# A change to a kernel

A Trainium2 kernel in raw Bass. Each change is traced through the code before it is run; then its result is given, and at the end why.

## The inputs

From the reference program:

~~~python
kernel_name = 'mk_gps_d1_gnn_r8_11a605'
~~~

The reference program's inputs, by name, type and shape:

~~~text
x: float32 [6250, 256]
src: int32 [106250]
dst: int32 [106250]
edge_attr_3: float32 [106250, 3]
L0_gnn_W: float32 [256, 256]
L0_gnn_a_src: float32 [8, 32]
L0_gnn_a_dst: float32 [8, 32]
L0_gnn_edge_W: float32 [256, 3]
L0_gnn_edge_b: float32 [256]
L0_gnn_bias: float32 [256]
L0_mix_W_qkv: float32 [256, 768]
L0_mix_b_qkv: float32 [768]
L0_mix_W_out: float32 [256, 256]
L0_mix_b_out: float32 [256]
L0_ffn_Wr: float32 [256, 8]
L0_ffn_br: float32 [8]
L0_ffn_ln_g: float32 [8, 256]
L0_ffn_ln_b: float32 [8, 256]
L0_ffn_W1: float32 [8, 256, 1024]
L0_ffn_b1: float32 [8, 1024]
L0_ffn_W2: float32 [8, 1024, 256]
L0_ffn_b2: float32 [8, 256]
~~~

## The kernel

This version passes the check below. Parts that the changes do not touch are left out, as marked.

~~~python
from contextlib import ExitStack
import numpy as np
import concourse.bass as bass
from concourse import mybir
F32 = mybir.dt.float32
I32 = mybir.dt.int32
BF16 = mybir.dt.bfloat16
ALU = mybir.AluOpType
ACT = mybir.ActivationFunctionType
AX = mybir.AxisListType
P = 128
N = 6250
C = 256
NT = -(-N // P)
NP = NT * P
LAST = N - (NT - 1) * P
HEADS, HD = 8, 32
E = 106250
EG = -(-E // P)
EP = EG * P
ROW = C + 2 * HEADS
REC = 32
CAP = 36
GS = 4
GMAX = CAP // GS
FRONT = 4
SO = 8
DC = 64
NC = 7
X = 8
FH = 1024
FT = 256
XCAP = -(-NP // FT) + 1
FMAX = (2 * NP - X) // FT + X
XW = C + 4
TR, OLD, MEET = 4, 24, 39
QR, AR, RB = 6, 14, 7
BIG = 1e30
LN_EPS = 1e-5
MASK = -4e30
FLOOR = 1e29
class Chain:
    def __init__(self, eng, sem, per=0):
        self.eng, self.sem, self.per, self.base, self.k = eng, sem, per, 0, 0
    def tile(self, t):
        self.base, self.k = t * self.per, 0
    def end(self):
        assert self.k == self.per, self.k
    def step(self, ins):
        ins.then_inc(self.sem, 1)
        self.k += 1
    def wait(self):
        self.eng.wait_ge(self.sem, self.base + self.k)
    def lag(self, n):
        self.eng.wait_ge(self.sem, self.base + self.k - n)
    def run(self, ins):
        self.step(ins)
        self.wait()
def after(eng, sem, value):
    if not isinstance(value, int) or value > 0:
        eng.wait_ge(sem, value)
def gate(eng, sem, value, passed):
    after(eng, sem, value)
    eng.sem_inc(passed, 1)
def by_parity(eng, g, body):
    with eng.If(g % 2 == 0):
        body(0)
    with eng.Else():
        body(1)
def loop(eng, start, end):
    return eng.bass.Fori(start, end, engines=bass.OrderedEngineSet([eng.engine]), head_slot={eng.engine: 0})
def steps(eng, n, step, ring=2):
    for t in range(ring):
        step(t, t)
    groups = (n - 1) // ring
    with loop(eng, 1, groups) as i:
        for b in range(ring):
            step(ring * i + b, b)
    for t in range(ring * groups, n):
        step(t, t % ring)
def bc(ap, axis, n):
    shape = list(ap.shape)
    shape.insert(axis, n)
    return ap.unsqueeze(axis).to_broadcast(shape)
def at_tile(buf, t):
    return buf[:, bass.ds(t, 1), :].rearrange("p a c -> p (a c)")
def places(v, ch, mm, onehot, scan, small, below, total, ones, classes, pad):
# ... lines 88 to 94 left out
    ch.run(v.tensor_copy(tot, total[:, 0:c]))
    if pad is not None:
        pad(tot)
    ch.run(v.tensor_tensor_scan(off, ones[:, 0:c], tot, 0.0, ALU.mult, ALU.add))
# ... lines 99 to 103 left out
def gps_kernel(nc, x, dst_i, src_i, attr, wqk_in, bqk_in, wvT_in, bv_in, wout_in, bout_in, gbias_in, whT_in,
               wh_in, asd_in, erow_in, wr_in, br_in, lng_in, lnb_in, w1, b1_in, w2, b2_in,
               ident_in, tri_in, sel_in, iota_in, node_in, out):
    table = nc.dram_tensor("table", [NP, ROW], F32).ap()
    recs = nc.dram_tensor("recs", [EP + FRONT, REC], BF16).ap()
    q2d = nc.dram_tensor("q2d", [NP, C], F32).ap()
    aggs = nc.dram_tensor("aggs", [NP, C], F32).ap()
    xnd = nc.dram_tensor("xnd", [NP, C], F32).ap()
    hperm = nc.dram_tensor("hperm", [NP, ROW], F32).ap()
    xs = nc.dram_tensor("xs", [X * XCAP * FT, XW], F32).ap()
    acc = nc.dram_tensor("acc", [NP + 2 * P, C], F32).ap()
    with ExitStack() as top:
        def sb(name, shape, dt=F32, ctx=top):
            return ctx.enter_context(nc.sbuf_tensor(name, shape, dt))
        def sem(name, ctx=top):
            return ctx.enter_context(nc.semaphore(name))
        def recycled(names, ctx):
            made = [nc.alloc_semaphore(name=name) for name in names]
            def clear():
                nc.clear_and_free_semaphores(made)
                nc.all_engine_barrier()
            ctx.callback(clear)
            return made
        psum = top.enter_context(nc.psum_tensor("psum", [P, 8 * 512], F32))
        bank = [psum[:, 512 * i:512 * i + 512] for i in range(8)]
# ... lines 129 to 151 left out
        with ExitStack() as ph:
# ... lines 153 to 167 left out
            with ExitStack() as hs:
                BL = EG // 3
                RG = EG // 3
# ... lines 171 to 229 left out
                XT = [bank[0][:, 0:C], bank[3][:, 0:C]]
                HP = [bank[1][:, 0:ROW], bank[2][:, 0:ROW]]
                MP = [bank[6][:, 0:C], bank[7][:, 0:C]]
                CASTS = {2: (0, 1), 4: (0, 2), 13: (1, 0), 15: (1, 1), 17: (1, 2), 24: (2, 0), 26: (2, 1), 28: (2, 2)}
                REPEATS = {6: (0, 1), 8: (0, 2), 19: (1, 1), 21: (1, 2), 30: (2, 1), 32: (2, 2)}
                BEFORE, TOTAL = bank[4][:, 64:64 + DC], bank[4][:, 128:128 + DC]
                with nc.Block() as block:
# ... lines 237 to 248 left out
                        def load_x(c):
                            full = min(NC * c + NC, NT - 1)
                            sp.dma_start(xm[:, NC * c:full, :],
                                         x[NC * c * P:full * P, :].rearrange("(t p) c -> p t c", p=P)).then_inc(ld_x[c], 16)
                            if full < NC * c + NC:
                                sp.wait_ge(pad_ready, 1)
                                sp.dma_start(xm[0:LAST, NT - 1, :], x[(NT - 1) * P:N, :]).then_inc(ld_x[c], 16)
# ... lines 256 to 286 left out
                        def place_rows(t, rows, done):
                            pool.indirect_dma_start(hperm, bass.IndirectOffsetOnAxis(ap=place_i[:, t:t + 1], axis=0),
                                                    rows, None).then_inc(done, 16)
# ... lines 290 to 344 left out
                        def following():
                            pe.wait_ge(first_ready, 1)
                            pe.matmul(bank[4][:, 0:NT], shift[:], first[:, 0:NT], start=True, stop=False)
                            pe.matmul(bank[4][:, 0:NT], wrap[:], first[:, 1:NT + 1], start=False, stop=True).then_inc(next_mm, 1)
                        def counts():
                            pe.wait_ge(cnt_ready, 1)
                            pe.matmul(BEFORE, tri[:], small[:, 0, :], start=True, stop=True, skip_group_check=True)
                            pe.matmul(TOTAL, ones[:], small[:, 0, :], start=True, stop=True,
                                      skip_group_check=True).then_inc(cnt_mm, 1)
                        def sorted_meta(c):
                            after(pe, vals_ready, 1)
                            pe.wait_ge(hot_ready, c + 1)
                            for t in range(NC * c, NC * c + NC):
                                mm = pe.matmul(bank[5][:, 0:3 * NT], hot_lo[:, t, :], vals[:, t, :, :].rearrange("p a e -> p (a e)"),
                                               start=(t == 0), stop=(t == NT - 1))
                            if c == NT // NC - 1:
                                mm.then_inc(meta_mm, 1)
# ... lines 362 to 370 left out
                    def _(act):
# ... lines 372 to 393 left out
                        def cast(k, j):
                            g = slice(RG * k, RG * k + RG)
                            if j:
                                act.wait_ge(att_rest, 2 * k + j)
                            elif k:
                                act.wait_ge(st_rec, 16 * k)
                                act.wait_ge(st_front, 16)
                            else:
                                act.wait_ge(ld_att, 32)
                            act.copy(rec[:, :, 3 * j:3 * j + 3], att[:, g, :]).then_inc(att_cast, 1)
                        def repeat(k, j):
                            act.wait_ge(att_cast, 3 * k + 3)
                            ch.step(act.copy(rec[:, :, 9 * j:9 * j + 9], rec[:, :, 0:9]))
                        def send(k):
                            ch.wait()
                            act.wait_ge(src_ready, k + 1)
                            if k == 0:
                                act.dma_start(recs[0:FRONT, :], rec[0:FRONT, 0, :]).then_inc(st_front, 16)
                            act.dma_start(recs_v[:, RG * k:RG * k + RG, :], rec[:]).then_inc(st_rec, 16)
                        def deviation(c):
                            ts = slice(NC * c, NC * c + NC)
                            act.wait_ge(var_ready, c + 1)
                            act.activation(sd[:, ts], mv[:, ts, 1], ACT.Sqrt, bias=eps[:, 0:1]).then_inc(sd_ready, 1)
# ... lines 417 to 435 left out
                    def _(v):
# ... lines 437 to 456 left out
                        def rest(k, j):
                            g = slice(RG * k, RG * k + RG)
                            v.wait_ge(att_cast, 3 * k + j + 1)
                            v.tensor_tensor(att[:, g, :], att[:, g, :], rec[:, :, 3 * j:3 * j + 3], ALU.subtract).then_inc(att_rest, 1)
                            if j:
                                v.tensor_copy(rec[:].bitcast(I32)[:, :, REC // 2 - 1], srci[:, g]).then_inc(src_ready, 1)
                        def stats(c):
                            ts = slice(NC * c, NC * c + NC)
                            v.wait_ge(ld_x[c], 32 if c == NT // NC - 1 else 16)
                            for t in range(NC * c, NC * c + NC):
                                ch.step(v.bn_stats(st[:, t - NC * c, :], xm[:, t, :]))
                            for t in range(NC * c, NC * c + NC):
                                ch.lag(NC - 1)
                                ch.step(v.bn_aggr(mv[:, t, :], st[:, t - NC * c, :]))
                            ch.wait()
                            v.sem_inc(var_ready, 1)
                        def norm(c):
                            ts = slice(NC * c, NC * c + NC)
                            v.wait_ge(sd_ready, c + 1)
                            ch.run(v.reciprocal(rs[:, ts], sd[:, ts]))
                            ch.run(v.scalar_tensor_tensor(out=off[:, ts], in0=mv[:, ts, 0], scalar=-1.0, in1=rs[:, ts],
                                                          op0=ALU.mult, op1=ALU.mult))
                            v.sem_inc(norm_ready, 1)
                        def blocks(c):
                            ts = slice(NC * c, NC * c + NC)
                            for t in range(NC * c, NC * c + NC):
                                ch.lag(3)
                                ch.step(v.tensor_scalar(below[:, t % 4, :], bnd[:], nodef[:, t:t + 1], None, ALU.is_lt, ALU.add,
                                                        accum_out=blk[:, t:t + 1]))
                            ch.wait()
                            ch.run(v.tensor_scalar(blk[:, ts], blk[:, ts], -1.0, 0.0, ALU.add, ALU.max))
                            ch.run(v.tensor_copy(blki[:, ts], blk[:, ts]))
                            v.sem_inc(blk_ready, 1)
# ... lines 490 to 583 left out
                        slots, groups, lead, run = (small[:, i, 0:NT] for i in (0, 1, 2, 3))
                        upto = small[:, 4, 0:NT]
                        gi = info[:, :, 0]
                        ch.run(v.tensor_scalar(slots, dmax[:], float(GS + 1), float(CAP), ALU.max, ALU.min))
# ... lines 588 to 604 left out
                        ch.run(v.tensor_tensor_scan(run, ones[:, 0:NT], groups, 0.0, ALU.mult, ALU.add))
                        ch.run(v.tensor_copy(upto[:, 0:1], run[:, NT - 1:NT]))
                        ch.run(v.tensor_scalar(run, run, upto[:, 0:1], -1.0, ALU.subtract, ALU.mult))
                        ch.run(v.tensor_copy(info[:, :, 5], run))
                        ch.run(v.tensor_scalar(groups, dmax[:], float(CAP), None, ALU.is_gt))
                        ch.run(v.tensor_reduce(run[:, 0:1], groups, AX.X, ALU.add))
                        ch.run(v.tensor_copy(over[:], run[:, 0:1]))
                        ch.step(v.memset(fetch[:, NT, :], 0))
                        ch.run(v.tensor_copy(upto, metas[:, :, 1]))
                        ch.run(v.tensor_tensor(upto, upto, lead, ALU.subtract))
                        ch.run(v.tensor_scalar(upto, upto, float(FRONT), float(E + FRONT), ALU.add, ALU.min))
                        ch.run(v.tensor_copy(fetch[:, 0:NT, 0], upto))
                        ch.run(v.tensor_tensor(upto, degs[:], lead, ALU.add))
                        slot = bc(iota[:, 0:CAP], 1, NT)
                        past = onehot[:, 0:NT * CAP].rearrange("p (t s) -> p t s", t=NT)
                        ch.step(v.tensor_tensor(mask[:], slot, bc(lead, 2, CAP), ALU.is_lt))
                        ch.run(v.tensor_tensor(past, slot, bc(upto, 2, CAP), ALU.is_ge))
                        ch.run(v.tensor_tensor(mask[:], mask[:], past, ALU.max))
                        ch.run(v.tensor_scalar(mask[:], mask[:], MASK, None, ALU.mult))
        with ExitStack() as ed:
            msave = sb("msave", [P, NT, HEADS], ctx=ed)
            lsave = sb("lsave", [P, NT, HEADS], ctx=ed)
            recb = sb("recb", [P, 2, CAP * REC], BF16, ctx=ed)
            recT = sb("recT", [P, 2, GMAX, P], BF16, ctx=ed)
            hbuf = sb("hbuf", [P, 2, CAP, ROW], ctx=ed)
            hd = sb("hd", [P, 2, ROW], ctx=ed)
            stg = sb("stg", [P, 2, 1], I32, ctx=ed)
            prod = sb("prod", [P, 2, GS, C], ctx=ed)
            msg = sb("msg", [P, 2, GS, C], ctx=ed)
            al = sb("al", [P, 2, (CAP + 1) * HEADS], ctx=ed)
            rl = sb("rl", [P, HEADS], ctx=ed)
            xrow = sb("xrow", [P, 2, C], ctx=ed)
            xTe = sb("xTe", [P, C], ctx=ed)
            ksq = sb("ksq", [P, C], ctx=ed)
            qsq = sb("qsq", [P, C], ctx=ed)
            kn = sb("kn", [P, C], ctx=ed)
            k4 = sb("k4", [P, C], ctx=ed)
            ksum = sb("ksum", [P, 1], ctx=ed)
            rk = sb("rk", [P, 2], ctx=ed)
            qsum = sb("qsum", [P, NT, 2], ctx=ed)
            qnorm = sb("qnorm", [P, 2, NT], ctx=ed)
            cols = sb("cols", [P, 8], ctx=ed)
            oo = sb("oo", [P, 2, C], ctx=ed)
            rec_i = recb[:].bitcast(I32).rearrange("p b (s r) -> p b s r", s=CAP)
            al4 = al[:].rearrange("p b (s h) -> p b s h", h=HEADS)
            pr = bank[6][:, 0:(CAP + 1) * HEADS]
            pr3 = pr.rearrange("p (s h) -> p s h", h=HEADS)
            def heads(ap):
                return ap.rearrange("p (h d) -> p h d", h=HEADS)
            with ExitStack() as eb:
                staged, rec_turned, rec_ready, z_ready, prod_done, red_done = (
                    sem(s, eb) for s in ("staged", "rec_turned", "rec_ready", "z_ready", "prod_done", "red_done"))
                al_ready, exp_ready, msg_ready, acc_done, hd_used, oo_ready, c_soft, hbuf_clear = (
                    sem(s, eb) for s in ("al_ready", "exp_ready", "msg_ready", "acc_done", "hd_used", "oo_ready",
                                         "c_soft", "hbuf_clear"))
                ld_xn = [sem(f"ld_xn{i}", eb) for i in range(2)]
                xt_mm, xte_ready, qk_mm, ksq_ready, q_ready, sq_done, rk_ready, kn_ready, k4_ready, g_mm, st_q, c_rk = (
                    sem("n_" + s, eb) for s in ("xt_mm", "xte_ready", "qk_mm", "ksq_ready", "q_ready", "sq_done", "rk_ready",
                                                "kn_ready", "k4_ready", "g_mm", "st_q", "c_rk"))
                zero_ready, ss_ready, rs_ready, gt_ready, kv_mm, c_end = (
                    sem("n_" + s, eb) for s in ("zero_ready", "ss_ready", "rs_ready", "gt_ready", "kv_mm", "c_end"))
                ld_rec = [sem(f"ld_rec{i}", eb) for i in range(2)]
                ld_h = [sem(f"ld_h{i}", eb) for i in range(2)]
                ld_hd = [sem(f"ld_hd{i}", eb) for i in range(2)]
                st_oo = [sem(f"st_oo{i}", eb) for i in range(2)]
                Z = [psum[:, 1024 * i:1024 * i + 1024].rearrange("p (s c) -> p s c", s=GS) for i in range(2)]
                RT = bank[4].bitcast(BF16)
                AC = bank[5]
                QK, GP, CP = bank[4], bank[7], bank[6][:, 300:304]
                def is_last(t):
                    return isinstance(t, int) and t == NT - 1
                def is_at(t, k):
                    return isinstance(t, int) and t == k
                def groups_of(eng, t):
                    return eng.value_load(info[0:1, bass.ds(t, 1), 0], min_val=2, max_val=GMAX)
                def groups_before(eng, t):
                    return eng.value_load(info[0:1, bass.ds(t, 1), 1], min_val=0, max_val=GMAX * NT)
                def rows_upto(eng, t):
                    return eng.value_load(info[0:1, bass.ds(t, 1), 2], min_val=16, max_val=16 * CAP * (NT // 2 + 1))
                with nc.Block() as block:
                    @block.sync
                    def _(sp):
                        def load(t, b):
                            sp.dma_start(xrow[:, b, :], xnd[bass.ds(t * P, P), :]).then_inc(ld_xn[b], 16)
                        def load_own(t, b):
                            sp.dma_start(hd[:, b, :], hperm[bass.ds(t * P, P), :]).then_inc(ld_hd[b], 16)
                        def store(t, b):
                            after(sp, oo_ready, t + 1)
                            sp.dma_start(aggs[bass.ds(t * P, P), :], oo[:, b, :]).then_inc(st_oo[b], 16)
                        def tile(t, b):
                            if not is_last(t):
                                after(sp, hd_used, t)
                                load_own(t + 1, 1 - b)
                            if not is_at(t, 0):
                                store(t - 1, 1 - b)
                            after(sp, q_ready, t + 1)
                            sp.dma_start(q2d[bass.ds(t * P, P), :], qsq[:]).then_inc(st_q, 16)
                            if not is_last(t):
                                after(sp, g_mm, t)
                                load(t + 1, 1 - b)
                        load_own(0, 0)
                        load(0, 0)
                        steps(sp, NT, tile)
                        store(NT - 1, (NT - 1) % 2)
                        sp.wait_ge(st_q, 16 * NT)
                        sp.wait_ge(st_oo[0], 16 * 25)
                        sp.wait_ge(st_oo[1], 16 * 24)
                    @block.gpsimd
                    def _(pool):
                        def fetch_tile(t, b):
                            pool.indirect_dma_start(recb[:, b, :], None, recs, bass.IndirectOffsetOnAxis(
                                ap=stg[:, b, :], axis=0)).then_inc(ld_rec[b], 16)
                        def gather(b, s):
                            pool.indirect_dma_start(hbuf[:, b, s, :], None, table, bass.IndirectOffsetOnAxis(
                                ap=rec_i[:, b, s, REC // 2 - 1:REC // 2], axis=0)).then_inc(ld_h[b], 16)
                        def tile(t, b):
                            n = groups_of(pool, t)
                            lead = pool.value_load(info[0:1, bass.ds(t, 1), 3], min_val=0, max_val=GS - 1)
                            older = None if isinstance(t, int) and t < 2 else groups_before(pool, t - 2)
                            if older is not None:
                                gate(pool, msg_ready, older + 2, passed)
                            gate(pool, ld_rec[b], 8 * (t - b) + 16, passed)
                            for s in range(GS - 1):
                                with pool.If(lead < s + 1):
                                    gather(b, s)
                            for s in range(GS - 1, 2 * GS):
                                gather(b, s)
                            if not is_last(t):
                                gate(pool, staged, t + 2, passed)
                                if not is_at(t, 0):
                                    gate(pool, ld_h[1 - b], rows_upto(pool, t - 1), passed)
                                    gate(pool, rec_turned, 2 * t, passed)
                                fetch_tile(t + 1, 1 - b)
                            if older is not None:
                                gate(pool, msg_ready, groups_before(pool, t - 1), passed)
                            def further(k):
                                with pool.If(n > k):
                                    for s in range(GS * k, GS * k + GS):
                                        gather(b, s)
                                    if k + 1 < GMAX:
                                        further(k + 1)
                            further(2)
                        gate(pool, staged, 1, passed)
                        fetch_tile(0, 0)
                        pool.wait_ge(hbuf_clear, 2)
                        steps(pool, NT, tile)
                    @block.tensor
                    def _(pe):
                        def turn(t, b):
                            after(pe, ld_rec[b], 8 * (t - b) + 16)
                            after(pe, rec_ready, 2 * t)
                            for k in range(GMAX - 1):
                                mm = pe.transpose(RT[:, P * k:P * k + P], recb[:, b, P * k:P * k + P], ident_bf[:])
                            mm.then_inc(rec_turned, 1)
                        def turn_last(t, b):
                            pe.transpose(RT[:, 0:P], recb[:, b, P * (GMAX - 1):P * GMAX], ident_bf[:]).then_inc(rec_turned, 1)
                            after(pe, rec_ready, 2 * t + 2)
                        def encode(b, k, before):
                            if before is not None or k > 1:
                                after(pe, prod_done, (0 if before is None else before) + max(k - 1, 0))
                            for q in range(2):
                                mm = pe.matmul(psum[:, 1024 * (k % 2) + 512 * q:1024 * (k % 2) + 512 * q + 512],
                                               recT[:, b, k, :],
                                               ew[:].rearrange("p s c -> p (s c)")[:, 512 * q:512 * q + 512],
                                               start=True, stop=True)
                            mm.then_inc(z_ready, 1)
                        def collect(b, k, before):
                            after(pe, msg_ready, before + k + 1)
                            for s in range(GS):
                                mm = pe.matmul(AC[:, 0:C], ident[:], msg[:, k % 2, s, :],
                                               start=(k == 0 and s == 0), stop=False, skip_group_check=True)
                            mm.then_inc(acc_done, 1)
                        def transposed(t, b):
                            after(pe, ld_xn[b], 8 * (t - b) + 16)
                            for o in range(2):
                                mm = pe.transpose(QK[:, P * o:P * o + P], xrow[:, b, P * o:P * o + P], ident[:])
                            mm.then_inc(xt_mm, 1)
                        def project(t):
                            after(pe, xte_ready, t + 1)
                            pe.matmul(QK[:], ones[0:1, :], bqk[0:1, :, :].rearrange("p a c -> p (a c)"), start=True, stop=False,
                                      skip_group_check=True)
                            for o in range(2):
                                mm = pe.matmul(QK[:], xTe[:, P * o:P * o + P], wqk[:, o, :, :].rearrange("p a c -> p (a c)"),
                                               start=False, stop=(o == 1), skip_group_check=True)
                            mm.then_inc(qk_mm, 1)
                        def sums(t, b, n):
                            after(pe, k4_ready, t + 1)
                            for o in range(2):
                                pe.matmul(GP[:, C * o:C * o + C], xrow[0:n, b, P * o:P * o + P], kn[0:n, :],
                                          start=False, stop=False, skip_group_check=True)
                                pe.matmul(CP[:, o:o + 1], kn[0:n, P * o:P * o + P], ones[0:n, 0:1],
                                          start=False, stop=False, skip_group_check=True)
                                mm = pe.matmul(CP[:, 2 + o:3 + o], k4[0:n, P * o:P * o + P], ones[0:n, 0:1],
                                               start=False, stop=False, skip_group_check=True)
                            mm.then_inc(g_mm, 1)
                        def tile(t, b):
                            n, before = groups_of(pe, t), 0 if is_at(t, 0) else groups_before(pe, t)
                            after(pe, sq_done, t)
                            if not is_last(t):
                                nn, upto = groups_of(pe, t + 1), groups_before(pe, t + 1)
                                turn(t + 1, 1 - b)
                                after(pe, rec_ready, 2 * t + 3)
                                for k in range(2):
                                    encode(1 - b, k, upto)
                                turn_last(t + 1, 1 - b)
                            transposed(t, b)
                            after(pe, oo_ready, t)
                            for k in range(2):
                                collect(b, k, before)
                            def further(k):
                                if is_last(t):
                                    with pe.If(n > k):
                                        collect(b, k, before)
                                        if k + 1 < GMAX:
                                            further(k + 1)
                                else:
                                    with pe.If(nn > k):
                                        encode(1 - b, k, upto)
                                        with pe.If(n > k):
                                            collect(b, k, before)
                                        if k + 1 < GMAX:
                                            further(k + 1)
                            if not is_last(t):
                                with pe.If(nn > 2):
                                    encode(1 - b, 2, upto)
                            project(t)
                            with pe.If(n > 2):
                                collect(b, 2, before)
                            further(3)
                            if not is_at(t, 0):
                                sums(t - 1, 1 - b, P)
                        pe.wait_ge(zero_ready, 1)
                        zeros = prod[:, 0, :, :].rearrange("p s c -> p (s c)")
                        pe.matmul(GP[:], zeros[:, 0:P], zeros[:, 0:2 * C], start=True, stop=False, skip_group_check=True)
                        pe.matmul(CP, zeros[:, 0:P], zeros[:, 0:4], start=True, stop=False,
                                  skip_group_check=True).then_inc(zero_ready, 1)
                        turn(0, 0)
                        pe.wait_ge(rec_ready, 1)
                        turn_last(0, 0)
                        for k in range(2):
                            encode(0, k, None)
                        n0 = groups_of(pe, 0)
                        for k in range(2, GMAX):
                            with pe.If(n0 > k):
                                encode(0, k, None)
                        steps(pe, NT, tile)
                        sums(NT - 1, (NT - 1) % 2, LAST)
                        pe.wait_ge(gt_ready, 1)
                        for cb in range(2):
                            for o in range(2):
                                mm = pe.matmul(bank[0][:, C * cb:C * cb + C], msg[:, 0, o, P * cb:P * cb + P], wmo[:, o, :],
                                               start=(o == 0), stop=(o == 1), skip_group_check=True)
                        mm.then_inc(kv_mm, 1)
                    @block.scalar
                    def _(act):
                        def stage(t, b):
                            act.copy(stg[:, b, :], at_tile(fetch, t)).then_inc(staged, 1)
                        def turned(t, b):
                            after(act, rec_turned, 2 * t + 1)
                            act.copy(recT[:, b, 0:GMAX - 1, :].rearrange("p k e -> p (k e)"), RT).then_inc(rec_ready, 1)
                            after(act, rec_turned, 2 * t + 2)
                            act.copy(recT[:, b, GMAX - 1, :], RT[:, 0:P]).then_inc(rec_ready, 1)
                        def scaled(t):
                            after(act, rk_ready, t + 1)
                            act.activation(kn[:], ksq[:], ACT.Copy, scale=rk[:, 1:2]).then_inc(kn_ready, 1)
                            after(act, kn_ready, t + 1)
                            act.activation(k4[:], kn[:], ACT.Square).then_inc(k4_ready, 1)
                        def squares(t):
                            after(act, qk_mm, t + 1)
                            act.activation(ksq[:], QK[:, C:2 * C], ACT.Square, accum_out=ksum[:]).then_inc(ksq_ready, 1)
                            after(act, st_q, t * 16)
                            act.activation(qsq[:], QK[:, 0:C], ACT.Square,
                                           accum_out=qsum[:, bass.ds(t, 1), 0]).then_inc(q_ready, 1)
                            after(act, q_ready, t + 1)
                            act.activation(QK[:, C:2 * C], qsq[:], ACT.Square,
                                           accum_out=qsum[:, bass.ds(t, 1), 1]).then_inc(sq_done, 1)
                        def tile(t, b):
                            if not is_last(t):
                                if not is_at(t, 0):
                                    after(act, z_ready, groups_before(act, t))
                                turned(t + 1, 1 - b)
                            if not (is_last(t) or is_at(t, NT - 2)):
                                after(act, ld_rec[b], 8 * (t - b) + 16)
                                stage(t + 2, b)
                            after(act, al_ready, t + 1)
                            after(act, g_mm, t - 1)
                            act.activation(pr[:, 0:CAP * HEADS], al[:, b, 0:CAP * HEADS], ACT.Exp).then_inc(exp_ready, 1)
                            after(act, xt_mm, t + 1)
                            act.copy(xTe[:], QK[:, 0:C]).then_inc(xte_ready, 1)
                            if not is_at(t, 0):
                                scaled(t - 1)
                            squares(t)
                        stage(0, 0)
                        stage(1, 1)
                        turned(0, 0)
                        steps(act, NT, tile)
                        act.wait_ge(g_mm, NT - 1)
                        scaled(NT - 1)
                        act.activation(qnorm[:, 0, :], qsum[:, :, 1], ACT.Sqrt).then_inc(rs_ready, 1)
                        act.wait_ge(ss_ready, 1)
                        act.activation(cols[:, 6:8], cols[:, 2:4], ACT.Sqrt).then_inc(rs_ready, 1)
                    @block.vector
                    def _(v):
                        ch = Chain(v, c_soft, 8)
                        def factor(t):
                            after(v, ksq_ready, t + 1)
                            v.tensor_scalar(rk[:, 0:1], ksum[:], 1e-7, None, ALU.add).then_inc(c_rk, 1)
                            after(v, c_rk, t + 1)
                            after(v, kn_ready, t)
                            v.reciprocal(rk[:, 1:2], rk[:, 0:1]).then_inc(rk_ready, 1)
                        def score(b, k, before):
                            after(v, z_ready, before + k + 1)
                            if k > 1:
                                after(v, red_done, before + k - 1)
                            v.scalar_tensor_tensor(out=prod[:, k % 2, :, :], in0=Z[k % 2], scalar=0.0,
                                                   in1=bc(hd[:, b, 0:C], 1, GS), op0=ALU.max, op1=ALU.mult).then_inc(prod_done, 1)
                            after(v, prod_done, before + k + 1)
                            v.tensor_reduce(al[:, b, GS * HEADS * k:GS * HEADS * (k + 1)],
                                            prod[:, k % 2, :, :].rearrange("p s (h d) -> p (s h) d", h=HEADS),
                                            AX.X, ALU.add).then_inc(red_done, 1)
                        def weigh(b, k, before):
                            if k > 1:
                                after(v, acc_done, before + k - 1)
                            s = slice(GS * k, GS * k + GS)
                            v.tensor_tensor(msg[:, k % 2, :, :].rearrange("p s (h d) -> p s h d", h=HEADS),
                                            hbuf[:, b, s, 0:C].rearrange("p s (h d) -> p s h d", h=HEADS),
                                            bc(pr3[:, s, :], 3, HD), ALU.mult).then_inc(msg_ready, 1)
                        def finish(t, b, upto):
                            after(v, st_oo[b], 8 * (t - b))
                            after(v, acc_done, upto)
                            v.tensor_tensor(heads(oo[:, b, :]), heads(AC[:, 0:C]), bc(rl[:], 2, HD),
                                            ALU.mult).then_inc(oo_ready, 1)
                        def tile(t, b):
                            ch.tile(t)
                            n, before = groups_of(v, t), 0 if is_at(t, 0) else groups_before(v, t)
                            upto = v.snap(before + n)
                            a3 = al4[:, b, 0:CAP, :]
                            top = msave[:, bass.ds(t, 1), :].rearrange("p a h -> p (a h)")
                            after(v, red_done, upto)
                            ch.run(v.tensor_tensor(a3, a3, bc(mask[:, bass.ds(t, 1), :].rearrange("p a s -> p (a s)"), 2, HEADS), ALU.add))
                            ch.run(v.tensor_tensor(a3, a3, bc(hd[:, b, C + HEADS:ROW], 1, CAP), ALU.add))
                            v.sem_inc(hd_used, 1)
                            after(v, ld_h[b], rows_upto(v, t))
                            ch.run(v.tensor_tensor(a3, a3, hbuf[:, b, :, C:C + HEADS], ALU.add))
                            ch.run(v.scalar_tensor_tensor(out=a3, in0=a3, scalar=0.2, in1=a3, op0=ALU.mult, op1=ALU.max))
                            ch.run(v.tensor_reduce(top, al4[:, b, :, :].rearrange("p s h -> p h s"), AX.X, ALU.max))
                            v.tensor_tensor(a3, a3, bc(top, 1, CAP), ALU.subtract).then_inc(al_ready, 1)
                            if not is_at(t, 0):
                                factor(t - 1)
                                finish(t - 1, 1 - b, before)
                            if not is_last(t):
                                nn = groups_of(v, t + 1)
                                after(v, ld_hd[1 - b], 8 * (t + b) + 16)
                                score(1 - b, 0, upto)
                            after(v, exp_ready, t + 1)
                            weigh(b, 0, before)
                            total = lsave[:, bass.ds(t, 1), :].rearrange("p a h -> p (a h)")
                            ch.step(v.tensor_reduce(total, pr3[:, 0:CAP, :].rearrange("p s h -> p h s"), AX.X, ALU.add))
                            weigh(b, 1, before)
                            ch.wait()
                            ch.run(v.tensor_scalar(rl[:], total, 1e-10, None, ALU.max))
                            ch.run(v.reciprocal(rl[:], rl[:]))
                            if not is_last(t):
                                score(1 - b, 1, upto)
                            def further(k):
                                if is_last(t):
                                    with v.If(n > k):
                                        weigh(b, k, before)
                                        if k + 1 < GMAX:
                                            further(k + 1)
                                else:
                                    with v.If(nn > k):
                                        with v.If(n > k):
                                            weigh(b, k, before)
                                        score(1 - b, k, upto)
                                        if k + 1 < GMAX:
                                            further(k + 1)
                            further(2)
                            ch.end()
                            if is_last(t):
                                finish(t, b, upto)
                        v.memset(prod[:, 0, :, :], 0.0).then_inc(zero_ready, 1)
                        v.memset(hbuf[:, :, 0:GS - 1, :], 0.0).then_inc(hbuf_clear, 1)
                        v.memset(hbuf[:, :, GS - 1:CAP, C:C + HEADS], 0.0).then_inc(hbuf_clear, 1)
                        v.memset(al[:], -FLOOR)
                        v.wait_ge(hbuf_clear, 2)
                        v.wait_ge(zero_ready, 2)
                        v.wait_ge(ld_hd[0], 16)
                        n0 = groups_of(v, 0)
                        for k in range(2):
                            score(0, k, 0)
                        for k in range(2, GMAX):
                            with v.If(n0 > k):
                                score(0, k, 0)
                        steps(v, NT, tile)
                        en = Chain(v, c_end)
                        factor(NT - 1)
                        v.wait_ge(rs_ready, 1)
                        en.run(v.tensor_scalar(qnorm[:, 1, :], qsum[:, :, 0], 1e-7, None, ALU.add))
                        en.run(v.reciprocal(qnorm[:, 1, :], qnorm[:, 1, :]))
                        en.run(v.tensor_tensor(qnorm[:, 0, :], qnorm[:, 0, :], qnorm[:, 1, :], ALU.mult))
                        en.run(v.tensor_scalar(qnorm[:, 0, :], qnorm[:, 0, :], 1e-12, None, ALU.max))
                        en.run(v.reciprocal(qnorm[:, 0, :], qnorm[:, 0, :]))
                        en.run(v.tensor_tensor(qscale[:], qnorm[:, 0, :], qnorm[:, 1, :], ALU.mult))
                        v.wait_ge(g_mm, NT)
                        en.run(v.tensor_copy(cols[:, 0:4], CP))
                        v.sem_inc(ss_ready, 1)
                        en.run(v.tensor_copy(msg[:, 0, 0:2, :].rearrange("p o c -> p (o c)"), GP[:]))
                        v.sem_inc(gt_ready, 1)
                        v.wait_ge(rs_ready, 2)
                        en.run(v.tensor_scalar(cols[:, 4:6], cols[:, 6:8], 1e-12, float(np.sqrt(N)), ALU.max, ALU.mult))
                        en.run(v.reciprocal(cols[:, 4:6], cols[:, 4:6]))
                        v.wait_ge(kv_mm, 1)
                        for cb in range(2):
                            en.run(v.scalar_tensor_tensor(out=kvo[:, cb, :], in0=bvo[:], scalar=cols[:, cb:cb + 1],
                                                          in1=bank[0][:, C * cb:C * cb + C], op0=ALU.mult, op1=ALU.add))
                            en.run(v.tensor_scalar(kvo[:, cb, :], kvo[:, cb, :], cols[:, 4 + cb:5 + cb], None, ALU.mult))
            with ExitStack() as eo:
                rest = sb("o_rest", [P, 2], ctx=eo)
                oidx = sb("oidx", [P, 2], I32, ctx=eo)
                onum = sb("onum", [P, 1], ctx=eo)
                mneg = sb("mneg", [P, SO], ctx=eo)
                vmax = sb("vmax", [P, 2, HEADS], ctx=eo)
                run_l = sb("run_l", [P, HEADS], ctx=eo)
                run_o = sb("run_o", [P, C], ctx=eo)
                c_tile, c_chunk, off_ready, turned, rec_ready, z_ready, al_ready, exp_ready, msg_ready, acc_done = (
                    sem("o_" + s, eo) for s in ("c_tile", "c_chunk", "off_ready", "turned", "rec_ready", "z_ready",
                                                "al_ready", "exp_ready", "msg_ready", "acc_done"))
                ld_row, ld_rec, ld_hd, ld_h, row_inv, row_done, st_row = (
                    sem("o_" + s, eo) for s in ("ld_row", "ld_rec", "ld_hd", "ld_h", "row_inv", "row_done", "st_row"))
                SG = SO // GS
                def over_tiles(eng, tile):
                    n = eng.value_load(over[0:1, 0:1], min_val=0, max_val=NT)
                    with eng.If(n > 0):
                        with eng.Fori(0, n) as j:
                            tile(eng.snap(NT - 1 - j), j)
                def over_chunks(eng, t, chunk):
                    n = eng.value_load(info[0:1, bass.ds(t, 1), 4], min_val=1, max_val=E // SO + 1)
                    before = eng.value_load(info[0:1, bass.ds(t, 1), 5], min_val=0, max_val=E)
                    with eng.Fori(0, n) as c:
                        chunk(eng.snap(before + c))
                with nc.Block() as block:
                    @block.sync
                    def _(sp):
                        def tile(t, j):
                            sp.dma_start(oo[:, 0, :], aggs[bass.ds(t * P, P), :]).then_inc(ld_row, 16)
                            after(sp, row_done, j + 1)
                            sp.dma_start(aggs[bass.ds(t * P, P), :], oo[:, 1, :]).then_inc(st_row, 16)
                            after(sp, st_row, 16 * j + 16)
                            sp.sem_inc(passed, 1)
                        over_tiles(sp, tile)
                    @block.gpsimd
                    def _(pool):
                        def chunk(q):
                            gate(pool, off_ready, q + 1, passed)
                            pool.indirect_dma_start(recb[:, 0, 0:SO * REC], None, recs, bass.IndirectOffsetOnAxis(
                                ap=oidx[:, 1:2], axis=0)).then_inc(ld_rec, 16)
                            pool.indirect_dma_start(hd[:, 0, :], None, table, bass.IndirectOffsetOnAxis(
                                ap=oidx[:, 0:1], axis=0)).then_inc(ld_hd, 16)
                            gate(pool, ld_rec, 16 * q + 16, passed)
                            for s in range(SO):
                                pool.indirect_dma_start(hbuf[:, 0, s, :], None, table, bass.IndirectOffsetOnAxis(
                                    ap=rec_i[:, 0, s, REC // 2 - 1:REC // 2], axis=0)).then_inc(ld_h, 16)
                        over_tiles(pool, lambda t, j: over_chunks(pool, t, chunk))
# ... lines 1069 to 1089 left out
                    def _(act):
                        def chunk(q):
                            after(act, turned, q + 1)
                            act.copy(recT[:, 0, 0:SG, :].rearrange("p k e -> p (k e)"), RT[:, 0:SG * P]).then_inc(rec_ready, 1)
                            after(act, al_ready, q + 1)
                            act.activation(pr[:, 0:(SO + 1) * HEADS], al[:, 0, 0:(SO + 1) * HEADS], ACT.Exp).then_inc(exp_ready, 1)
                        over_tiles(act, lambda t, j: over_chunks(act, t, chunk))
                    @block.vector
                    def _(v):
# ... lines 1099 to 1101 left out
                        def tile(t, j):
                            tl.tile(j)
# ... lines 1104 to 1112 left out
                            def chunk(q):
                                ch.tile(q)
# ... lines 1115 to 1165 left out
        with ExitStack() as rf:
# ... lines 1167 to 1182 left out
            hot2 = sb("hot2", [P, X, RB], ctx=rf)
            both = sb("both", [P, X * RB], ctx=rf)
            scan = sb("r_scan", [P, X * RB], ctx=rf)
            best = sb("best", [P, 8, RB], ctx=rf)
# ... lines 1187 to 1221 left out
            QT, MX, UT, LG, RK = bank[0], bank[1:3], bank[3], bank[4:6], bank[6]
            FM = FH // P
            HB = bank[1:5]
            NB = NT // RB
            LAG = 6
            WEIGHTS = {16: (0, 0), 22: (0, 1), 32: (1, 0), 38: (1, 1)}
            def tiles_of(eng, e):
                return (eng.value_load(xinfo[0:1, e, 0:1], min_val=1, max_val=XCAP),
                        eng.value_load(xinfo[0:1, e, 1:2], min_val=0, max_val=FMAX))
            with nc.Block() as block:
                @block.sync
                def _(sp):
                    for dst, src in ((wr[:], wr_in.rearrange("(o p) c -> p o c", p=P)), (br[:], br_in), (nodes[:], node_in)):
                        sp.dma_start(dst, src).then_inc(ld_wr, 16)
                    def load(t):
                        after(sp, q_mm, t - QR + 1)
                        sp.dma_start(qrow[:, t % QR, :], q2d[t * P:t * P + P, :]).then_inc(ld_q[t % QR], 16)
# ... lines 1239 to 1243 left out
                    def weights(e, half):
                        if half == 0:
                            sp.dma_start(fw1[:, e, :, :], w1[e].rearrange("(o p) f -> p o f", p=P)).then_inc(ld_w[e], 16)
                        else:
                            sp.dma_start(fw2[:, e, :, :], w2[e].rearrange("(m p) c -> p m c", p=P)).then_inc(ld_w[e], 16)
                    for t in range(NT):
# ... lines 1250 to 1264 left out
                    def rows(e, c):
                        return xs[bass.ds(c * FT + e * XCAP * FT, FT), :].rearrange("(r p) c -> p r c", p=P)
# ... lines 1267 to 1285 left out
                    def fetch(t):
                        after(pool, a_used, t - AR + 1)
                        pool.indirect_dma_start(arow[:, t % AR, :], None, aggs, bass.IndirectOffsetOnAxis(
                            ap=place_i[:, t:t + 1], axis=0)).then_inc(ld_a[t % AR], 16)
# ... lines 1290 to 1350 left out
                    def turn(i):
                        after(pe, ld_xr, (i + 1) * 16)
                        for o in range(2):
                            for r in range(2):
                                mm = pe.transpose(bank[0][:, FT * o + P * r:FT * o + P * r + P], xr[:, r, P * o:P * o + P], ident[:])
                        mm.then_inc(x_mm, 1)
# ... lines 1357 to 1418 left out
                def _(v):
# ... lines 1420 to 1435 left out
                    over = "p c t -> p t c"
                    b3 = both[:].rearrange("p (c t) -> p c t", c=X)
                    s3 = scan[:].rearrange("p (c t) -> p c t", c=X)
                    m1, i1, d, ex, m2, i2, w_a, w_b = (best[:, k, :] for k in range(8))
                    def pick(top, at, hot):
                        ch.run(v.tensor_reduce(top, lg[:].rearrange(over), AX.X, ALU.max))
                        ch.run(v.tensor_tensor(low[:], lg[:], bc(top, 1, X), ALU.is_lt))
                        ch.run(v.scalar_tensor_tensor(out=low[:], in0=low[:], scalar=float(X), in1=rank, op0=ALU.mult, op1=ALU.add))
                        ch.run(v.tensor_reduce(at, low[:].rearrange(over), AX.X, ALU.min))
                        ch.run(v.tensor_tensor(hot[:], rank, bc(at, 1, X), ALU.is_equal))
                    def route(i):
# ... lines 1447 to 1457 left out
                        ch.step(v.tensor_copy(stage.bitcast(I32)[:, :, C + 3], nodes[:, ts]))
                        ch.step(v.tensor_tensor_scan(scan[:], ones[:, 0:X * RB], both[:], 0.0, ALU.mult, ALU.add))
                        ch.run(v.tensor_tensor_scan(cnt[:, 1, :], ones[:, 0:X], cnt[:, 0, :], 0.0, ALU.mult, ALU.add))
                        v.wait_ge(ex_out, i + 1)
# ... lines 1462 to 1548 left out
                    for e in range(X):
                        n, before = tiles_of(v, e)
                        with loop(v, 0, n) as c:
# ... lines 1552 to 1556 left out
                            gate(v, x_mm, i + 3, passed)
                            with v.If(c + 1 < n):
                                evac(e, i * 6 + 6)
                            with v.Else():
                                evac(min(e + 1, X - 1), i * 6 + 6)
                            for r in range(2):
# ... lines 1563 to 1568 left out
def kernel(**inputs):
# ... lines 1570 to 1572 left out
    def rows(v):
        return np.ascontiguousarray(np.broadcast_to(v.reshape(1, -1), (P, v.size)))
    def edges(v, fill):
        pad = np.full((EP - E,) + v.shape[1:], fill, v.dtype)
        return np.ascontiguousarray(np.concatenate([v, pad]).reshape((P, EG) + v.shape[1:]))
# ... lines 1578 to 1609 left out
    args = [nc.dram_tensor(k, v.shape, mybir.dt.from_np(v.dtype), kind="ExternalInput").ap() for k, v in given.items()]
    out = nc.dram_tensor("out", (N, C), F32, kind="ExternalOutput").ap()
# ... lines 1612 to 1614 left out
~~~

## The check

Each version is built for the chip and then run in the instruction-level simulator with its race detector on. The run must end, and the outputs must be finite and agree with the reference within bounds. A version can fail by a data race, a semaphore race, a deadlock, NaN or inf, wrong values, a read of memory that it has not written, or a refusal by the build. The simulator fills memory that was never written with NaN and refuses most reads of bytes that still belong to an earlier tile.

## Change 1, to the kernel above

~~~diff
--- before.py
+++ after.py
@@ -808,31 +808,37 @@
                                     encode(1 - b, k, upto)
                                 turn_last(t + 1, 1 - b)
                             transposed(t, b)
+                            project(t)
+                            if not is_at(t, 0):
+                                sums(t - 1, 1 - b, P)
+                            if not is_last(t):
+                                with pe.If(nn > 2):
+                                    encode(1 - b, 2, upto)
                             after(pe, oo_ready, t)
                             for k in range(2):
                                 collect(b, k, before)
                             def further(k):
-                                if is_last(t):
-                                    with pe.If(n > k):
-                                        collect(b, k, before)
-                                        if k + 1 < GMAX:
-                                            further(k + 1)
-                                else:
-                                    with pe.If(nn > k):
-                                        encode(1 - b, k, upto)
+                                with pe.If(n > k):
+                                    collect(b, k, before)
+                                    if k + 1 < GMAX:
+                                        further(k + 1)
+                            def both(k):
+                                with pe.If(nn > k):
+                                    encode(1 - b, k, upto)
+                                    with pe.If(n > k - 1):
+                                        collect(b, k - 1, before)
+                                    if k + 1 < GMAX:
+                                        both(k + 1)
+                                    else:
                                         with pe.If(n > k):
                                             collect(b, k, before)
-                                        if k + 1 < GMAX:
-                                            further(k + 1)
-                            if not is_last(t):
-                                with pe.If(nn > 2):
-                                    encode(1 - b, 2, upto)
-                            project(t)
-                            with pe.If(n > 2):
-                                collect(b, 2, before)
-                            further(3)
-                            if not is_at(t, 0):
-                                sums(t - 1, 1 - b, P)
+                                with pe.Else():
+                                    with pe.If(n > k - 1):
+                                        collect(b, k - 1, before)
+                            if is_last(t):
+                                further(2)
+                            else:
+                                both(3)
                         pe.wait_ge(zero_ready, 1)
                         zeros = prod[:, 0, :, :].rearrange("p s c -> p (s c)")
                         pe.matmul(GP[:], zeros[:, 0:P], zeros[:, 0:2 * C], start=True, stop=False, skip_group_check=True)
~~~

### Trace

1. The diff has one place, `tile` of the PE block.
   - Hunk a: `project(t)` (bank 4, xTe, `xte_ready`, `qk_mm`) moves up to directly behind `transposed(t)`.
   - Hunk b: `sums(t - 1, 1 - b, P)` moves from the end of the tile to before all collects. It touches bank 7 (GP), bank 6 columns 300:304 (CP), xrow, kn, k4, `k4_ready` and `g_mm`.
   - Hunk c: `encode(1 - b, 2, upto)` (banks 0–1, `prod_done`, `z_ready`) moves ahead of `after(pe, oo_ready, t)`.
   - Hunk d: `further` is reduced to collects, used from k=2 on the last tile.
   - Hunk e: `both(k)` starts at 3. It encodes k, then collects k-1, and its `Else` collects k-1.

2. Hunk a: can `project(t)` wait for something that needs a collect of tile t? It waits `xte_ready` t+1. ACT gives that after exp(t), which needs `al_ready` t+1 and `g_mm` t-1, plus `xt_mm` t+1. `al_ready` t+1 needs `red_done` for all of tile t's groups, whose encodes were issued during PE tile t-1 (in the prologue for t=0). For t=1, `g_mm` >= 0 passes at once. For t=48 it asks for 47, reached by sums(46) in tile 47. No cycle arises.
   In bank 4, `transposed` writes QK[:, 0:256]. ACT's `act.copy(xTe[:], QK[:, 0:C])` precedes `xte_ready`, and only then does `project` write. The next tile starts with `after(pe, sq_done, t)`, behind the last ACT access to QK. Bank 4 is still ordered.

3. Hunk c: encode 2 of tile t+1 waits `prod_done` >= upto+1, which is `score(1 - b, 0, upto)`. The vector runs it after `finish(t - 1)` and before `weigh(b, 0)`. `finish` needs `acc_done` >= before, supplied by the collects of tile t-1, already issued. `score` needs `ld_hd`; the load follows `hd_used`, raised earlier in the same vector tile. Score 0 does not need a collect of tile t, so encode 2 can go first.

4. Hunk e with numbers: n=4, nn=5.
   - PE: encode 2; collect 0, 1; encode 3 (`prod_done` upto+2), collect 2; encode 4 (`prod_done` upto+3), collect 3; then k=5 takes `Else` and tests n>4, false. Four collects and encodes 2, 3, 4.
   - Vector: weigh 0, weigh 1, score 1, weigh 2 (`acc_done` before+1), score 2, weigh 3 (`acc_done` before+2), score 3, score 4.
   - Encode 4 waits for score 2, which stands before weigh 3. Weigh 3 wants collect 1, already done.
   - For any k, encode k needs score k-2 and collect k-1 needs weigh k-1, which needs collect k-3. All lie earlier.
   At nn=9, k=8 emits encode 8, collect 7 and the inner collect 8. At nn=2, k=3 goes to `Else` with n>2.
   Could n exceed nn and lose collects? The lines that set the groups are partly left out. The vector's `further` already weighs group k only under `nn > k`, so the replaced scheme relied on n <= nn too; under that relation the new one collects each group exactly once.

5. Hunk d: on t=48, `further(2)` collects 2..n-1 nested, each waiting for its `msg_ready`. The vector's last-tile branch does the same, and `finish(48)` waits `acc_done` upto. Counts agree. Each `pe.Else()` directly follows its outer `pe.If`, the form `by_parity` uses.

6. AC in bank 5: the first collect with `start=True` still stands behind `after(pe, oo_ready, t)`, so finish(t-1) has read AC. The encodes moved in front touch only banks 0–3. Z reuse is gated by `prod_done`.

7. Hunk b, deadlock side. `sums(t - 1)` waits `k4_ready` t. ACT's `scaled(t - 1)` needs `rk_ready` t from `factor(t - 1)`, which needs `ksq_ready` t from the previous ACT tile and `kn_ready` t-1. The vector runs `factor` directly after `al_ready`, before any weigh. No collect of tile t is involved, so no hang.
   SBUF side: kn and k4 are overwritten by scaled(t) in ACT tile t+1, after that tile's `g_mm` >= t, which is sums(t-1) done. xrow[1-b] is reloaded after `g_mm` t. Both stay closed.

8. Hunk b, PSUM side. `CP = bank[6][:, 300:304]` and `pr = bank[6][:, 0:(CAP + 1) * HEADS]`, columns 0:296. Both lie in bank 6, and both use all 128 partitions. Who uses pr during tile t? ACT's exp writes it. Then the vector reads it in `weigh(b, 0)`, in the `tensor_reduce(total, pr3[...])`, in `weigh(b, 1)` and in the later weighs.
   Exp(t) against sums(t-1): `k4_ready` t is raised by an ACT instruction issued after exp, and the strict FIFO order puts it behind. Exp(t+1) waits `g_mm` >= t. That pair is closed.

9. What orders sums(t-1) against the vector's reads of pr in tile t? In the old text, sums came after every collect of tile t, and `after(pe, msg_ready, before + k + 1)` put it behind the last weigh, with the total reduce earlier on the vector queue. That cover is gone. The new waits in front of sums are `xte_ready` t+1 and `k4_ready` t. Through `rk_ready` they reach back only to `factor(t - 1)`, which precedes weigh 0. In the other direction, the weighs wait on `exp_ready`, and on `acc_done` for k>1. Weigh 0, the reduce and weigh 1 have no wait on `g_mm` or any later PE event.

10. First occurrence, t=1: ACT finishes exp, raises `exp_ready` 2, copies xTe, writes kn and k4, and raises `k4_ready` 1. PE projects and issues sums(0), whose second matmul writes CP in bank 6. After the same `exp_ready`, the vector can be in weigh 0, streaming 1024 elements per partition against pr, then the 288-element reduce and weigh 1. Nothing orders the two streams, and their lengths make overlap likely. The pattern repeats through t=48.

11. Do disjoint columns excuse it? The Trainium skill's PSUM page says a TensorE write and a VectorE read in the same bank and quadrant collide even at disjoint columns, raise `PSUM_COLLISION` and can return wrong read data, so guarding must be by bank and quadrant. All four quadrants are shared here. The replaced order kept bank 6 separated this way, and ACT's `after(act, g_mm, t - 1)` stands before the exp into pr, earlier than kn reuse requires. The suspicion stands.

12. Weighing: the group counts, encode/collect interleave, bank 4, bank 5, xrow, kn and k4 all close. The unclosed item is sums(t-1) writing CP in bank 6 beside the vector's reads of pr, from t=1. The byte ranges differ, so a byte-only detector would leave this version clean; with conflicts judged per bank it is reported. The expected result is a PSUM bank conflict, reported as a data race.

Verdict before the run: it fails with a data race (chance of passing: 17 in 100).

### Result

The version failed with a data race.

~~~text
PsumBankConflict: PSUM bank conflict (core 0): DVE READ(psum) and the earlier PE WRITE(psum) both use PSUM bank 6, partitions 0-31, and nothing orders them: the earlier instruction is PE instruction #529 and engine DVE is only synchronized with PE instructions through #518.
Prior Instruction I-4486 :  PE Matmult out=[dt.float32@psum_set+3375:[[4096, 128], [1, 1]]] in=[dt.float32@ones_set:[[128, 128], [1, 1]], dt.float32@k4_set+128:[[256, 128], [1, 128]]] start_tensor_calc=False stop_tensor_calc=False tile_size=(128, 128) tile_position=(0, 0)  update:S[n_g_mm]++1
Current Instruction I-6056 : DVE TensorTensor wait:S[exp_ready]>=2 out=[dt.float32@msg_set:[[2048, 128], [1, 1024]]] in=[dt.float32@hbuf_set+9792:[[19584, 128], [272, 4], [1, 256]], dt.float32@psum_set+3072:[[4096, 128], [1, 32], [0, 32]]] op=AluOpType.mult  update:S[msg_ready]++1
~~~

## Trying a fix

Steps 8 to 10 found it: the message's PE Matmult is `sums(0)` writing CP column 303 of bank 6, and the DVE read, waiting `exp_ready`>=2, is `weigh(1, 0)` of tile 1. `sums` must again follow the last collect; every weigh reads bank 6, so no earlier place suffices.

~~~diff
--- before.py
+++ after.py
@@ -810,6 +810,4 @@
                             transposed(t, b)
                             project(t)
-                            if not is_at(t, 0):
-                                sums(t - 1, 1 - b, P)
                             if not is_last(t):
                                 with pe.If(nn > 2):
@@ -840,4 +838,6 @@
                             else:
                                 both(3)
+                            if not is_at(t, 0):
+                                sums(t - 1, 1 - b, P)
                         pe.wait_ge(zero_ready, 1)
                         zeros = prod[:, 0, :, :].rearrange("p s c -> p (s c)")
~~~

At the tile's end, `sums` stands behind collects whose `msg_ready` waits cover every weigh and, through weigh 1, the reduce. The next exp still waits for `g_mm`. Early `project`, early encode 2 and the new interleave remain, and none of them needs `sums(t - 1)` earlier than the old order did. The remaining risk is a second fault in the `both` nesting that the first stop hid; the wait chain traced for it closes. Chance of passing: 91 in 100.

The patched version passed the check.

The pass confirms that `sums` at the tile's end removes the conflict; it was not run on a chip. The patch cures the fault and gives up hunk b. "must again follow the last collect" and "no earlier place suffices" are too strict: an added `after(v, g_mm, t)` before `weigh(b, 0, before)` would keep `sums` early without a deadlock, since `factor(t - 1)` stands ahead of it. No run tested that, nor any remaining hunk alone.

## Why change 1 failed

The deciding rule, from the Trainium skill's PSUM page and applied by the message, is that different engines must be ordered per PSUM bank and quadrant, even at disjoint columns. Before the change, the `msg_ready` waits inside the collects gave that order. A chip is exposed too: the page reports `PSUM_COLLISION` and wrong read data when such accesses overlap in time.

The trace in hindsight. The trace's forecast was right, and steps 8 to 11 decided it.

One clause of step 3 is false: `load_own(t + 1, 1 - b)` waits for `hd_used` >= t, and `v.sem_inc(hd_used, 1)` brings it to t in vector tile t-1, not earlier in the same vector tile. The conclusion of step 3 stands, since that value is reached even earlier.

Step 4 rested on n <= nn, inferred from the vector's `further` because the lines that set the groups are partly left out. The patched version keeps the early `project(t)`, the early `encode(1 - b, 2, upto)` and `both(3)`, so its pass supports the conclusions of steps 2 to 6 on the simulator. The doubt in step 12 whether conflicts are judged by byte or by bank is settled: by bank.

To carry over. When a matmul is moved past other PE work, list every tensor in its PSUM bank, not only its columns, and check that waits still order it against every other engine's reads and writes there in the same quadrants.
